# A change to a kernel

A Trainium2 kernel in raw Bass. Each change is traced through the code before it is run; then its result is given, and at the end why.

## The inputs

The reference program's inputs, by name, type and shape:

~~~text
dense_ctx: float32 [512, 16]
ids: int32 [512, 26]
tbl_0: float32 [12500, 32]
tbl_1: float32 [12500, 32]
tbl_2: float32 [1000, 32]
tbl_3: float32 [125000, 32]
tbl_4: float32 [12500, 32]
tbl_5: float32 [125000, 32]
tbl_6: float32 [1000, 32]
tbl_7: float32 [1000, 32]
tbl_8: float32 [12500, 32]
tbl_9: float32 [1000, 32]
tbl_10: float32 [1250, 32]
tbl_11: float32 [12500, 32]
tbl_12: float32 [125000, 32]
tbl_13: float32 [125000, 32]
tbl_14: float32 [1250, 32]
tbl_15: float32 [125000, 32]
tbl_16: float32 [1000, 32]
tbl_17: float32 [12500, 32]
tbl_18: float32 [1250, 32]
tbl_19: float32 [125000, 32]
tbl_20: float32 [12500, 32]
tbl_21: float32 [1250, 32]
tbl_22: float32 [125000, 32]
tbl_23: float32 [1250, 32]
tbl_24: float32 [1250, 32]
tbl_25: float32 [1250, 32]
W_top1: float32 [272, 512]
b_top1: float32 [512]
W_top2: float32 [512, 256]
b_top2: float32 [256]
W_top3: float32 [256, 1]
L0_rec_W1: float32 [128, 26, 26]
L0_rec_b1: float32 [128]
L0_rec_W2: float32 [128, 128, 26]
L0_rec_b2: float32 [128]
~~~

## The kernel

This version passes the check below. Parts that the changes do not touch are left out, as marked.

~~~python
from contextlib import ExitStack
import numpy as np
import concourse.bass as bass
from concourse import mybir
F32 = mybir.dt.float32
I32 = mybir.dt.int32
ALU = mybir.AluOpType
ACT = mybir.ActivationFunctionType
P = 128
EMB = 32
FIELDS = 26
HALF = FIELDS // 2
SHIFTS = HALF // 2 + 1
WRAP = SHIFTS - 1
HPAIR = HALF * SHIFTS
PAIRS = 2 * HPAIR + 1
C1 = PAIRS - P
C, D = (0, 5), (5, 6)
JLOW = 11
def inside(group, first):
    f0, size = group
    rows = []
    for d in range(size):
        rows.append((first, f0, d, size - d))
        first += size - d
    return rows
PC = inside(C, HPAIR)
PD = inside(D, PC[-1][0] + 1)
PONE = PD[-1][0] + 1
PCD = PONE + 1
# ... lines 31 to 33 left out
ONE = FIELDS
JW = FIELDS + 1
J1 = JW - JLOW
H = 128
BATCH = 512
TILES = BATCH // P
QUADS = 4
GROUPS = P // QUADS
GSTEP = 8
STEPS = GROUPS // GSTEP
GBANK = 4
NBANK = GBANK * QUADS
NSTEP = GSTEP * QUADS
GPROD = 4
PRODS = GROUPS // GPROD
COL_A = P + 64
COL_B = COL_A + HALF
PCOLS = COL_B + HALF + WRAP
M1 = 64 + HALF
CROSS = HALF * HALF
GRAM = J1 // 2
GSLOTS = 4
BANDS = [(64, 0, 4, 0), (96, 4, 4, 0), (0, 8, 3, 1), (32, 11, 2, 1)]
K1 = 96 + HALF
ORDER = [2, 6, 7, 9, 0, 1, 3, 4, 5, 8, 10, 11, 12, 16, 23, 24, 25, 13, 14, 15, 17, 18, 19, 20, 21, 22]
PARTS = [(0, 13, COL_A, 4), (13, 23, COL_B, 17), (23, 26, COL_B + 10, 23)]
LATE_PART = 2
BURST = 3
SMALL = [0, 1, 2, 3, 13, 14, 15, 16]
CHUNKS = [8, 8, 8, 8, 8, 10, 10, 10]
MAXC = max(CHUNKS)
SPLACE = [EMB * sum(CHUNKS[:e]) for e in range(len(SMALL) + 1)]
PICKS = [(0, 2), (2, 4), (4, 5), (5, 6), (6, 7), (7, 8)]
CROWS = P
CBITS = 7
NEEDS = [2, 6, 6]
WARM = 16
FILL = 16
D_CTX = 16
N_TOP1 = 512
N_TOP2 = 256
MT1 = N_TOP1 // P
MT2 = N_TOP2 // P
RING = [0, 1, 2, 3, 4, 5]
SETUP = [("fold", j, 2) for j in range(0, FIELDS, 2)]
SETUP += [("ctA", x, min(3, HALF - x)) for x in range(0, HALF, 3)]
SETUP += [("ctB", x, min(3, HALF - x)) for x in range(0, HALF, 3)]
SETUP += [("v0", j, min(4, FIELDS - j)) for j in range(HALF, FIELDS, 4)]
SETUP += [("v1", x, min(4, J1 - 1 - x)) for x in range(0, J1 - 1, 4)]
SETUP += [("v0", j, min(4, HALF - j)) for j in range(0, HALF, 4)]
DONE = {kind: q + 1 for q, (kind, first, n) in enumerate(SETUP)}
FOLDS = DONE["fold"]
HIGH = DONE["ctB"] + 4
HOME = [RING[q % len(RING)] for q in range(DONE["ctB"])] + [0, 1, 2, 0] + [3, 4, 5, 7] + [0, 1, 2, 0]
FREE = [max([p + 1 for p in range(q) if HOME[p] == HOME[q]], default=0) for q in range(len(SETUP))]
BEHIND = {6: 0, 8: 1, FOLDS - 1: 2, FOLDS: 3, FOLDS + 1: 4, FOLDS + 2: 5}
def dlrm_tower(nc, io, tables, out):
    with ExitStack() as ctx:
        def sb(name, shape, dt=F32):
            return ctx.enter_context(nc.sbuf_tensor(name, shape, dt))
        def sem(name):
            return ctx.enter_context(nc.semaphore(name))
        w1p = sb("w1p", [P, 2, PAIRS + 2 * CROSS])
        w1t = sb("w1t", [P, 2, 1 + GSLOTS, H])
        w2t = sb("w2t", [P, FIELDS, H])
        wt1 = sb("wt1", [P, 2, N_TOP1])
        wt1c = sb("wt1c", [D_CTX, N_TOP1])
        wt2 = sb("wt2", [P, MT1, N_TOP2])
        vec = sb("vec", [P, 9])
        dctx = sb("dctx", [D_CTX, BATCH])
        ident = sb("ident", [P, P])
        quad = sb("quad", [P, QUADS])
        b2x32 = sb("b2x32", [P, 1])
        w1s = sb("w1s", [P, PAIRS + 2 * CROSS])
        z1w = sb("z1w", [P, 1 + GSLOTS, H])
# ... lines 109 to 111 left out
        v1 = sb("v1", [P, GRAM, H])
        idx = sb("idx", [P, TILES, FIELDS], I32)
        idb = sb("idb", [P, TILES, len(SMALL) * P], I32)
# ... lines 115 to 127 left out
        t0 = sb("t0", [P, JW, P])
        t1 = sb("t1", [P, GRAM + GSLOTS, P])
        z = [sb(f"z{i}", [P, P]) for i in range(2)]
        h1 = sb("h1", [P, MT1, P])
        ones = h1[:, 0, :]
        h2 = sb("h2", [P, MT2, P])
        y = sb("y", [1, BATCH])
        bank = [ctx.enter_context(nc.psum_tensor(f"bank{i}", [P, 512], F32)) for i in range(8)]
        Z1, Z2 = bank[2], bank[1]
        L1 = [bank[3], bank[4], bank[5], bank[0]]
        L2, L3 = bank[1:3], bank[3]
        factor = bank[6][:, 0:GROUPS * HALF].rearrange("p (g f) -> p g f", f=HALF)
        def home(q):
            return bank[HOME[q]]
        def arrive(t, pick):
            return bank[6 + pick % 2] if t == 0 else bank[7]
        s_idx = [sem(f"s_idx{i}") for i in range(2)]
        s_got = [[sem(f"s_got{t}_{part}") for part in range(3)] for t in range(TILES)]
        s_w1p, s_w1t, s_vec, s_wt, s_small = (sem(n) for n in ("s_w1p", "s_w1t", "s_vec", "s_wt", "s_small"))
        s_idb = [sem(f"s_idb{i}") for i in range(2)]
        s_w2 = [sem(f"s_w2{i}") for i in range(2)]
        s_iota = sem("s_iota")
        s_oh = sem("s_oh")
        s_ch = sem("s_ch")
        s_em = sem("s_em")
        s_pick = sem("s_pick")
        s_sum = sem("s_sum")
        s_diag = sem("s_diag")
        s_late = sem("s_late")
        s_ident = sem("s_ident")
        s_w1s = sem("s_w1s")
        s_z1w = sem("s_z1w")
        s_pad = sem("s_pad")
        s_dv = sem("s_dv")
        s_cross = sem("s_cross")
        s_su = sem("s_su")
        s_sf = sem("s_sf")
# ... lines 165 to 168 left out
        s_pb = sem("s_pb")
        s_m0 = sem("s_m0")
        s_m1 = sem("s_m1")
        s_e0 = sem("s_e0")
        s_e1 = sem("s_e1")
        s_eg = sem("s_eg")
# ... lines 175 to 180 left out
        s_l2 = sem("s_l2")
        s_h2 = sem("s_h2")
        s_l3 = sem("s_l3")
        s_y = sem("s_y")
        s_out = sem("s_out")
        block = ctx.enter_context(nc.Block())
        @block.sync
        def _(sp):
            sp.dma_start(idx[:, 0, :], io["ids"][:, 0, :]).then_inc(s_idx[0], 16)
            sp.dma_start(w1p[:], io["w1p"]).then_inc(s_w1p, 16)
            sp.dma_start(w2t[:, 0:HALF, :], io["w2t"][:, 0:HALF, :]).then_inc(s_w2[0], 16)
            sp.dma_start(small[:], io["small"]).then_inc(s_small, 16)
            sp.dma_start(wt1[:], io["W_top1"][0:2 * H, :].rearrange("(c p) n -> p c n", p=P)).then_inc(s_wt, 16)
            sp.dma_start(wt1c[:], io["W_top1"][2 * H:2 * H + D_CTX, :]).then_inc(s_wt, 16)
            sp.dma_start(wt2[:], io["W_top2"].rearrange("(c p) n -> p c n", p=P)).then_inc(s_wt, 16)
            sp.wait_ge(s_y, TILES)
            sp.dma_start(out.rearrange("(o b) c -> o (b c)", o=1), y[:]).then_inc(s_out, 16)
            sp.wait_ge(s_out, 16)
        @block.gpsimd
        def _(pool):
            nc.gpsimd.memset(ones, 1.0).then_inc(s_ident, 1)
            pool.wait_ge(s_ident, 1)
            nc.gpsimd.affine_select(out=ident[:], in_=ones, compare_op=ALU.is_equal, fill=0.0, base=0,
                                    pattern=[[-1, P]], channel_multiplier=1).then_inc(s_ident, 1)
            nc.gpsimd.iota(place_of[:], pattern=[[0, 1]], base=0, channel_multiplier=1).then_inc(s_iota, 1)
            nc.gpsimd.iota(chunk_no[:], pattern=[[1, MAXC]], base=0, channel_multiplier=0).then_inc(s_iota, 1)
            for t in range(TILES):
                if t < 2:
                    pool.wait_ge(s_idx[t], 16)
                for part, (_, f1, _, g0) in enumerate(PARTS):
                    for f in range(g0, f1):
                        if f > g0 and (f - g0) % BURST == 0:
                            pool.wait_ge(s_got[t][part], 16 * (f - g0))
                        pool.indirect_dma_start(
                            rows[t][:, f, :], None, tables[f],
                            bass.IndirectOffsetOnAxis(ap=idx[:, t, f:f + 1], axis=0)).then_inc(s_got[t][part], 16)
                    pool.wait_ge(s_got[t][part], 16 * (f1 - g0))
        @block.tensor
        def _(pe):
            pe.wait_ge(s_ident, 2)
            for _ in range(WARM):
                nc.tensor.matmul(bank[7][:, 0:P], ident[:], ident[:], start=True, stop=True)
            def look_up(t, pick):
                e0, e1 = PICKS[pick]
                ps = arrive(t, pick)
                if pick == 0:
                    pe.wait_ge(s_oh, t + 1)
                if t == 0:
                    if pick == 0:
                        pe.wait_ge(s_small, 16)
                    if pick >= 2:
                        pe.wait_ge(s_pick, pick - 1)
                else:
                    pe.wait_ge(s_pick, t * len(PICKS) + pick)
                for e in range(e0, e1):
                    c = slice(SPLACE[e] - SPLACE[e0], SPLACE[e + 1] - SPLACE[e0])
                    mm = nc.tensor.matmul(ps[:, c], onehot[:, t % 2, e * P:(e + 1) * P],
                                          small[:, SPLACE[e]:SPLACE[e + 1]], start=True, stop=True)
                mm.then_inc(s_em, 1)
            def make(q):
                kind, x0, n = SETUP[q]
                ps = home(q)
                if FREE[q]:
                    pe.wait_ge(s_sf, FREE[q])
                if kind == "fold":
                    if x0 == 0:
                        pe.wait_ge(s_w1s, 1)
                        pe.wait_ge(s_w2[0], 16)
                    if x0 + n > HALF:
                        pe.wait_ge(s_w2[1], 16)
                    for i in range(n):
                        mm = nc.tensor.matmul(ps[:, i * PAIRS:(i + 1) * PAIRS], w2t[:, x0 + i, :], w1s[:, 0:PAIRS],
                                              start=True, stop=True)
                elif kind in ("ctA", "ctB"):
                    lo, c0 = (0, PAIRS) if kind == "ctA" else (HALF, PAIRS + CROSS)
                    for i in range(n):
                        mm = nc.tensor.matmul(ps[:, i * CROSS:(i + 1) * CROSS], w2t[:, lo + x0 + i, :],
                                              w1s[:, c0:c0 + CROSS], start=True, stop=True)
                elif kind == "v0":
                    if x0 in (0, HALF):
                        pe.wait_ge(s_cross, 2 if x0 else 3)
                    for i in range(n):
                        mm = nc.tensor.transpose(ps[:, i * H:(i + 1) * H], folded[:, x0 + i, 0:P], ident[:])
                elif kind == "v1":
                    if HOME[q] == 7:
                        pe.wait_ge(s_pick, len(PICKS))
                    for i in range(n):
                        mm = nc.tensor.transpose(ps[0:C1, i * H:(i + 1) * H], folded[:, JLOW + x0 + i, P:PAIRS], ident[:])
                mm.then_inc(s_su, 1)
            def step(t, s):
                b0 = 3 * (s % 2)
                if s == 0:
                    pe.wait_ge(s_pa, t + 1)
                    pe.wait_ge(s_diag, (t + 1) * LATE_PART)
                    pe.wait_ge(s_late, t + 1)
                if s == 1:
                    if t:
                        pe.wait_ge(s_y, t)
                    else:
                        pe.wait_ge(s_sf, DONE["v1"])
                if s >= 2:
                    pe.wait_ge(s_e0, t * STEPS + s - 1)
                for g in range(GSTEP):
                    G = s * GSTEP + g
                    if G % GPROD == 0:
                        pe.wait_ge(s_pb, t * PRODS + G // GPROD + 1)
                    m0 = bank[b0 + g // GBANK][:].rearrange("p (g r j) -> p g r j", g=GBANK, r=QUADS)
                    mm = nc.tensor.matmul(m0[:, g % GBANK, :, 0:JW], prod[:, G, 0:P], diag[:, G, :, :], start=True, stop=True)
                mm.then_inc(s_m0, 1)
                if s >= 2:
                    pe.wait_ge(s_e1, t * STEPS + s - 1)
                    pe.wait_ge(s_eg, t * STEPS + s - 1)
                for g in range(GSTEP):
                    G = s * GSTEP + g
                    m1 = bank[b0 + 2][0:M1, :].rearrange("p (g r j) -> p g r j", g=GSTEP, r=QUADS)
                    mm = nc.tensor.matmul(m1[:, g], prod[:, G, P:P + M1], diag[:, G, :, JLOW:], start=True, stop=True)
                mm.then_inc(s_m1, 1)
            def z2_low(j0, j1):
                for j in range(j0, j1):
                    nc.tensor.matmul(Z2[:, 0:P], v0[:, j, :], t0[:, j, :], start=j == 0, stop=False)
            def z2_high(t):
                for j in range(HALF, FIELDS):
                    nc.tensor.matmul(Z2[:, 0:P], v0[:, j, :], t0[:, j, :], start=False, stop=False)
                pe.wait_ge(s_e1, (t + 1) * STEPS)
                for x in range(GRAM):
                    k = slice(0, C1 if x == GRAM - 1 else 64 + C1)
                    mm = nc.tensor.matmul(Z2[:, 0:P], v1[k, x, :], t1[k, x, :], start=False, stop=x == GRAM - 1)
                mm.then_inc(s_z2, 1)
            def z1():
                nc.tensor.matmul(Z1[:, 0:P], z1w[:, 0, :], t0[:, ONE, :], start=True, stop=False)
                for x in range(GSLOTS):
                    mm = nc.tensor.matmul(Z1[:, 0:P], z1w[0:K1, 1 + x, :], t1[0:K1, GRAM + x, :], start=False,
                                          stop=x == GSLOTS - 1)
                mm.then_inc(s_z1, 1)
            def chunk(m):
                return slice(m * P, (m + 1) * P)
            def layer1(t):
                for m in range(MT1):
                    if m == MT1 - 1:
                        pe.wait_ge(s_z2s, t + 1)
                    nc.tensor.matmul(L1[m][:, 0:P], wt1c[:, chunk(m)], dctx[:, t * P:(t + 1) * P], start=True, stop=False)
                for m in range(MT1):
                    nc.tensor.matmul(L1[m][:, 0:P], wt1[:, 1, chunk(m)], z[1][:], start=False, stop=False)
                pe.wait_ge(s_z1s, t + 1)
                for m in range(MT1):
                    mm = nc.tensor.matmul(L1[m][:, 0:P], wt1[:, 0, chunk(m)], z[0][:], start=False, stop=True)
                    mm.then_inc(s_l1, 1)
            def layer2(t):
                for c in range(MT1):
                    pe.wait_ge(s_h1, t * MT1 + c + 1)
                    for m in range(MT2):
                        mm = nc.tensor.matmul(L2[m][:, 0:P], wt2[:, c, chunk(m)], h1[:, c, :], start=c == 0,
                                              stop=c == MT1 - 1)
                        if c == MT1 - 1:
                            mm.then_inc(s_l2, 1)
            def layer3(t):
                for c in range(MT2):
                    pe.wait_ge(s_h2, t * MT2 + c + 1)
                    mm = nc.tensor.matmul(L3[0:1, 0:P], vec[:, 7 + c:8 + c], h2[:, c, :], start=c == 0, stop=c == MT2 - 1)
                mm.then_inc(s_l3, 1)
            for q in range(DONE["ctB"]):
                make(q)
                if q in BEHIND:
                    look_up(0, BEHIND[q])
            pe.wait_ge(s_sf, FREE[DONE["ctB"]])
            for _ in range(FILL):
                nc.tensor.matmul(bank[0][:, 0:P], ident[:], ident[:], start=True, stop=True)
            for q in range(DONE["ctB"], DONE["v1"]):
                make(q)
            pe.wait_ge(s_sf, HIGH)
            pe.wait_ge(s_pad, 1)
            for t in range(TILES):
                more = t < TILES - 1
                for s in range(STEPS):
                    step(t, s)
                    if more:
                        if s == 0 and t == 0:
                            pe.wait_ge(s_sf, DONE["v1"])
                        look_up(t + 1, s)
                if t == 0:
                    pe.wait_ge(s_e0, STEPS - 1)
                    pe.wait_ge(s_e1, STEPS - 1)
                    pe.wait_ge(s_eg, STEPS - 1)
                    for q in range(DONE["v1"], len(SETUP)):
                        make(q)
                    pe.wait_ge(s_sf, len(SETUP))
                    pe.wait_ge(s_vec, 32)
                    pe.wait_ge(s_wt, 48)
                pe.wait_ge(s_e0, (t + 1) * STEPS)
                z2_low(0, 6)
                if more:
                    look_up(t + 1, 4)
                z2_low(6, HALF)
                if more:
                    look_up(t + 1, 5)
                z2_high(t)
                if t == 0:
                    pe.wait_ge(s_z1w, 1)
                pe.wait_ge(s_eg, (t + 1) * STEPS)
                z1()
                layer1(t)
                layer2(t)
                layer3(t)
        @block.scalar
        def _(act):
            act.dma_start(idb[:, 0, :], on_all(io["idt"], 0, 1)).then_inc(s_idb[0], 16)
            act.dma_start(w2t[:, HALF:FIELDS, :], io["w2t"][:, HALF:FIELDS, :]).then_inc(s_w2[1], 16)
            act.dma_start(idx[:, 1:TILES, :], io["ids"][:, 1:TILES, :]).then_inc(s_idx[1], 16)
            act.dma_start(vec[:], io["vec"]).then_inc(s_vec, 16)
            act.dma_start(w1t[:], io["w1t"]).then_inc(s_w1t, 16)
            act.dma_start(dctx[:], io["dctx"]).then_inc(s_vec, 16)
            act.dma_start(idb[:, 1:TILES, :].rearrange("p t n -> p (t n)"),
                          on_all(io["idt"], 1, TILES - 1)).then_inc(s_idb[1], 16)
            def take(q):
                kind, x0, n = SETUP[q]
                ps = home(q)
                act.wait_ge(s_su, q + 1)
                if kind == "fold":
                    ins = nc.scalar.copy(folded[:, x0:x0 + n, :],
                                         ps[:, 0:n * PAIRS].rearrange("p (j q) -> p j q", q=PAIRS))
                elif kind in ("ctA", "ctB"):
                    ins = nc.scalar.copy(ct[kind == "ctB"][:, x0:x0 + n, :, :].rearrange("p x b a -> p (x b a)"),
                                         ps[:, 0:n * CROSS])
                elif kind == "v0":
                    ins = nc.scalar.copy(v0[:, x0:x0 + n, :], ps[:, 0:n * H].rearrange("p (j h) -> p j h", h=H))
                elif kind == "v1":
                    if x0 == 0:
                        act.wait_ge(s_pad, 1)
                    src = ps[0:C1, 0:n * H].rearrange("p (j h) -> p j h", h=H)
                    slot = x0 // 2
                    ins = nc.scalar.copy(v1[0:C1, slot:slot + (n + 1) // 2, :], src[:, 0:n:2, :])
                    if n > 1:
                        ins = nc.scalar.copy(v1[64:64 + C1, slot:slot + n // 2, :], src[:, 1:n:2, :])
                ins.then_inc(s_sf, 1)
            def evict(t):
                for s in range(STEPS):
                    b0 = 3 * (s % 2)
                    act.wait_ge(s_m0, t * STEPS + s + 1)
                    if s == 0 and t:
                        act.wait_ge(s_z1, t)
                    n0 = s * NSTEP
                    for b in range(GSTEP // GBANK):
                        src = bank[b0 + b][:].rearrange("p (n j) -> p j n", n=NBANK)[:, 0:JW]
                        n = n0 + b * NBANK
                        ins = nc.scalar.copy(t0[:, :, n:n + NBANK], src)
                    ins.then_inc(s_e0, 1)
                    act.wait_ge(s_m1, t * STEPS + s + 1)
                    def low(p0, p, slots, js):
                        src = bank[b0 + 2][0:p, :].rearrange("p (n j) -> p j n", n=NSTEP)[:, js]
                        dst = t1[p0:p0 + p, slots, n0:n0 + NSTEP]
                        return nc.scalar.copy(dst, src)
                    low(0, C1, slice(0, GRAM), slice(0, J1, 2))
                    low(64, C1, slice(0, GRAM - 1), slice(1, J1 - 1, 2))
                    low(0, C1, slice(GRAM, GRAM + 1), slice(J1 - 1, J1)).then_inc(s_e1, 1)
            def spread(t, part, rs=range(QUADS)):
                f0, f1, col, _ = PARTS[part]
                if rs[0] == 0:
                    act.wait_ge(s_turn[part], t + 1)
                for r in rs:
                    ins = nc.scalar.activation(diag[:, :, r, f0:f1], prod[:, :, col:col + f1 - f0], ACT.Identity,
                                               scale=quad[:, r:r + 1])
                if rs[-1] == QUADS - 1:
                    ins.then_inc(s_diag, 1)
            def relu1(t):
                for m in range(MT1):
                    act.wait_ge(s_l1, t * MT1 + m + 1)
                    nc.scalar.activation(h1[:, m, :], L1[m][:, 0:P], ACT.Relu, bias=vec[:, 1 + m:2 + m]).then_inc(s_h1, 1)
            def relu2(t):
                for m in range(MT2):
                    act.wait_ge(s_l2, t * MT2 + m + 1)
                    nc.scalar.activation(h2[:, m, :], L2[m][:, 0:P], ACT.Relu, bias=vec[:, 5 + m:6 + m]).then_inc(s_h2, 1)
            def copy_y(t):
                act.wait_ge(s_l3, t + 1)
                nc.scalar.copy(y[0:1, t * P:(t + 1) * P].rearrange("p (r g) -> p r g", r=QUADS),
                               L3[0:1, 0:P].rearrange("p (g r) -> p r g", r=QUADS)).then_inc(s_y, 1)
            for q in range(DONE["ctB"]):
                take(q)
            spread(0, 0)
            for q in range(DONE["ctB"], HIGH):
                take(q)
            spread(0, 1)
            for q in range(HIGH, DONE["v1"]):
                take(q)
            for t in range(TILES):
                evict(t)
                if t == 0:
                    for q in range(DONE["v1"], len(SETUP)):
                        take(q)
                    act.wait_ge(s_vec, 32)
                if t < TILES - 1:
                    spread(t + 1, 0)
                act.wait_ge(s_z2, t + 1)
                nc.scalar.activation(z[1][:], Z2[:, 0:P], ACT.Identity, bias=b2x32[:, 0:1]).then_inc(s_z2s, 1)
                act.wait_ge(s_z1, t + 1)
                nc.scalar.copy(z[0][:], Z1[:, 0:P]).then_inc(s_z1s, 1)
                relu1(t)
                if t < TILES - 1:
                    spread(t + 1, 1, range(0, 3))
                relu2(t)
                if t < TILES - 1:
                    spread(t + 1, 1, range(3, QUADS))
                copy_y(t)
        @block.vector
        def _(dve):
            chain = [0]
            def link(ins):
                chain[0] += 1
                ins.then_inc(s_dv, 1)
            def linked():
                dve.wait_ge(s_dv, chain[0])
            link(nc.vector.memset(prod[:, :, PAIRS:COL_A], 0.0))
            link(nc.vector.memset(prod[:, :, PONE], 1.0))
            link(nc.vector.memset(quad[:], 0.0))
            link(nc.vector.memset(diag[:, :, :, PARTS[LATE_PART][0]:JW], 0.0))
            link(nc.vector.memset(v1[32:64, :, :], 0.0))
            linked()
            for r in range(QUADS):
                nc.vector.memset(quad[32 * r:32 * r + 32, r:r + 1], 1.0)
                link(nc.vector.memset(diag[32 * r:32 * r + 32, :, r, ONE], 1.0))
            def one_hot(t):
                if t < 2:
                    dve.wait_ge(s_idb[t], 16)
                link(nc.vector.tensor_scalar(idb[:, t, :], idb[:, t, :], CROWS - 1, None, ALU.bitwise_and))
                linked()
                nc.vector.tensor_scalar(onehot[:, t % 2, :], idb[:, t, :], placef_of[:, 0:1], None,
                                        ALU.is_equal).then_inc(s_oh, 1)
            dve.wait_ge(s_iota, 2)
            link(nc.vector.tensor_copy(placef_of[:], place_of[:]))
            link(nc.vector.tensor_copy(chunkf[:], chunk_no[:]))
            linked()
            dve.wait_ge(s_w1p, 16)
            nc.vector.tensor_tensor(w1s[:], w1p[:, 0, :], w1p[:, 1, :], ALU.add).then_inc(s_w1s, 1)
            one_hot(0)
            dve.wait_ge(s_idx[0], 16)
            dve.wait_ge(s_idx[1], 16)
            link(nc.vector.tensor_scalar(part_of[:], idx[:], CBITS, None, ALU.logical_shift_right))
            linked()
            link(nc.vector.tensor_copy(partf[:], part_of[:]))
            linked()
            for e0, f0 in ((0, 0), (4, HALF)):
                ins = nc.vector.tensor_tensor(chosen[:, :, e0:e0 + 4, :],
                                              with_dims(partf[:, 0, f0:f0 + 1], (FIELDS, TILES), (1, 4), (0, MAXC)),
                                              with_dims(chunkf[:], (0, TILES), (0, 4), (1, MAXC)), ALU.is_equal)
            ins.then_inc(s_ch, 1)
            link(nc.vector.memset(t1[:, GRAM:GRAM + GSLOTS, :], 0.0))
            link(nc.vector.memset(t1[32:64, 0:GRAM, :], 0.0))
            dve.wait_ge(s_vec, 32)
            nc.vector.tensor_scalar(b2x32[:], vec[:, 0:1], float(EMB), None, ALU.mult).then_inc(s_pad, 1)
            dve.wait_ge(s_w1t, 16)
            nc.vector.tensor_tensor(z1w[:], w1t[:, 0, :, :], w1t[:, 1, :, :], ALU.add).then_inc(s_z1w, 1)
            def pick(t, i):
                e0, e1 = PICKS[i]
                n, cs = e1 - e0, CHUNKS[e0]
                width = n * EMB * cs
                if t == 0 and i == 0:
                    dve.wait_ge(s_ch, 1)
                dve.wait_ge(s_em, t * len(PICKS) + i + 1)
                if t or i:
                    dve.wait_ge(s_sum, t * len(PICKS) + i)
                nc.vector.tensor_tensor(
                    picked[:, 0:width].rearrange("p (f k c) -> p f k c", f=n, c=cs),
                    arrive(t, i)[:, 0:width].rearrange("p (f k c) -> p f k c", f=n, c=cs),
                    with_dims(chosen[:, t, e0, 0:1], (MAXC, n), (0, EMB), (1, cs)), ALU.mult).then_inc(s_pick, 1)
                dve.wait_ge(s_pick, t * len(PICKS) + i + 1)
                nc.vector.tensor_reduce(rows[t][:, SMALL[e0]:SMALL[e0] + n, :],
                                        picked[:, 0:width].rearrange("p (f k c) -> p f k c", f=n, c=cs),
                                        mybir.AxisListType.X, ALU.add).then_inc(s_sum, 1)
            def fields_in(t, part):
                f0, f1, col, g0 = PARTS[part]
                n = f1 - f0
                dve.wait_ge(s_got[t][part], 16 * (f1 - g0))
                dve.wait_ge(s_sum, t * len(PICKS) + NEEDS[part])
                nc.vector.transpose(prod[:, :, col:col + n].rearrange("p g f -> p f g"),
                                    rows[t][:, f0:f1, :]).then_inc(s_turn[part], 1)
                dve.wait_ge(s_turn[part], t + 1)
                if part == 1:
                    dve.wait_ge(s_pa, t + 1)
                first = f0 % HALF
                nc.vector.tensor_copy(factor[:, :, first:first + n], prod[:, :, col:col + n]).then_inc(s_fac, 1)
                if part == LATE_PART:
                    for r in range(QUADS):
                        q = slice(32 * r, 32 * r + 32)
                        ins = nc.vector.tensor_copy(diag[q, :, r, f0:f1], prod[q, :, col:col + n])
                    ins.then_inc(s_late, 1)
            def half_a(t):
                if t:
                    dve.wait_ge(s_m1, t * STEPS)
                fields_in(t, 0)
                dve.wait_ge(s_fac, t * len(PARTS) + 1)
                products_a(nc.vector, prod, factor).then_inc(s_pa, 1)
            def half_b(t):
                fields_in(t, 1)
                nc.vector.tensor_copy(prod[:, :, COL_B + HALF:COL_B + HALF + WRAP],
                                      prod[:, :, COL_B:COL_B + WRAP]).then_inc(s_dup, 1)
                fields_in(t, 2)
                dve.wait_ge(s_dup, t + 1)
                dve.wait_ge(s_fac, (t + 1) * len(PARTS))
                for s in range(PRODS):
                    products_b(nc.vector, prod, factor, s * GPROD, GPROD).then_inc(s_pb, 1)
            def bands(t, s):
                if t and s == 0:
                    dve.wait_ge(s_z1, t)
                m1 = bank[3 * (s % 2) + 2]
                dve.wait_ge(s_m1, t * STEPS + s + 1)
                n = slice(s * NSTEP, (s + 1) * NSTEP)
                for p0, b, nb, slot in BANDS:
                    ins = nc.vector.tensor_copy(
                        t1[p0:p0 + HALF, GRAM + slot:GRAM + slot + nb, n],
                        m1[64:64 + HALF, :].rearrange(
                            "p (n j) -> p j n", n=NSTEP)[:, HALF - JLOW + b:HALF - JLOW + b + nb])
                ins.then_inc(s_eg, 1)
            def add(terms, second, last):
                if second:
                    linked()
                for dest, *term in terms:
                    if term[second] is not None:
                        ins = nc.vector.tensor_tensor(dest, dest, term[second], ALU.add)
                if last:
                    ins.then_inc(s_cross, 1)
                else:
                    link(ins)
            linked()
            for i in range(len(PICKS)):
                pick(0, i)
            half_a(0)
            dve.wait_ge(s_sf, DONE["fold"])
            low = low_terms(folded)
            add(low, 0, False)
            add(low, 1, True)
            dve.wait_ge(s_sf, DONE["ctA"])
            cross = cross_a(folded, ct[0])
            add(cross, 0, False)
            add(cross, 1, True)
            half_b(0)
            dve.wait_ge(s_sf, DONE["ctB"])
            cross = cross_b(folded, ct[1])
            for t in range(TILES):
                more = t < TILES - 1
                if more:
                    one_hot(t + 1)
                for s in range(STEPS):
                    bands(t, s)
                    if more:
                        pick(t + 1, s)
                    if t == 0 and s < 2:
                        add(cross, s, s == 1)
                if more:
                    for i in range(STEPS, len(PICKS)):
                        pick(t + 1, i)
                    half_a(t + 1)
                    half_b(t + 1)
def on_all(ids, t, n):
    return bass.AP(tensor=ids.tensor, offset=ids.offset + t * len(SMALL) * P, ap=[[0, P], [1, n * len(SMALL) * P]])
def with_dims(ap, *dims):
    return bass.AP(tensor=ap.tensor, offset=ap.offset, ap=[list(ap.ap[0])] + [list(d) for d in dims])
def weight(folded, j, pair, *dims):
    return with_dims(folded[:, j, pair:pair + 1], *[(dj * PAIRS + dp, n) for dj, dp, n in dims])
def low_terms(folded):
    terms = []
    nd = D[1]
    for col, o, d, n in PC:
        terms.append((weight(folded, D[0], col, (1, 0, nd), (0, 1, n)),
                      weight(folded, o + d, PCD + o * nd, (0, 1, nd), (1, nd, n)),
                      weight(folded, o, PCD + (o + d) * nd, (0, 1, nd), (1, nd, n)) if d else None))
    for col, o, d, n in PD:
        terms.append((weight(folded, 0, col, (1, 0, C[1]), (0, 1, n)),
                      weight(folded, o + d, PCD, (0, nd, C[1]), (1, 1, n)),
                      weight(folded, o, PCD + d, (0, nd, C[1]), (1, 1, n)) if d else None))
    e_src = (0, P12 - P11, 2)
    e_dst = (1, 0, 2)
    for col, o, d, n in PC + PD:
        terms.append((weight(folded, JLOW, col, e_dst, (0, 1, n)),
                      weight(folded, o + d, P11 + o, e_src, (1, 1, n)),
                      weight(folded, o, P11 + o + d, e_src, (1, 1, n)) if d else None))
    terms.append((weight(folded, JLOW, PCD, e_dst, (0, nd, C[1]), (0, 1, nd)),
                  weight(folded, D[0], P11, e_src, (0, 1, C[1]), (1, 0, nd)),
                  weight(folded, 0, P11 + D[0], e_src, (1, 0, C[1]), (0, 1, nd))))
    terms.append((weight(folded, JLOW, P11, e_dst, (0, 1, JLOW)),
                  weight(folded, 0, P11 + JLOW, e_src, (1, 0, JLOW)), None))
    terms.append((weight(folded, JLOW + 1, P12, (0, 1, JLOW)),
                  weight(folded, 0, P12 + JLOW + 1, (1, 0, JLOW)), None))
    return terms
def crossed(ct, x, a, *dims):
    return with_dims(ct[:, x, 0, a:a + 1], (HALF, HALF), *[(dx * HALF * HALF + da, n) for dx, da, n in dims])
def cross_a(folded, ct):
    def dest(col, *dims):
        return weight(folded, HALF, col, (1, 0, HALF), *dims)
    terms = []
    for col, o, d, n in PC + PD:
        terms.append((dest(col, (0, 1, n)), crossed(ct, o + d, o, (1, 1, n)),
                      crossed(ct, o, o + d, (1, 1, n)) if d else None))
    terms.append((dest(PCD, (0, D[1], C[1]), (0, 1, D[1])),
                  crossed(ct, D[0], 0, (0, 1, C[1]), (1, 0, D[1])),
                  crossed(ct, 0, D[0], (1, 0, C[1]), (0, 1, D[1]))))
    for x, col in ((JLOW, P11), (JLOW + 1, P12)):
        terms.append((dest(col, (0, 1, x + 1)), crossed(ct, x, 0, (0, 1, x + 1)), None))
        terms.append((dest(col, (0, 1, x)), None, crossed(ct, 0, x, (1, 0, x))))
    return terms
def cross_b(folded, ct):
    terms = []
    for d in range(SHIFTS):
        for i, n, up in ((0, HALF - d, d), (HALF - d, d, d - HALF)):
            if n:
                terms.append((weight(folded, 0, d * HALF + i, (1, 0, HALF), (0, 1, n)),
                              crossed(ct, i + up, i, (1, 1, n)), crossed(ct, i, i + up, (1, 1, n)) if d else None))
    return terms
def products_a(eng, prod, factor):
    def field(f, n=1):
        return prod[:, :, COL_A + f:COL_A + f + n]
    for col, o, d, n in PC + PD:
        eng.tensor_tensor(prod[:, :, col:col + n], factor[:, :, o:o + n], field(o + d, n), ALU.mult)
    eng.tensor_tensor(prod[:, :, PCD:P11].rearrange("p g (c d) -> p g c d", d=D[1]),
                      with_dims(factor[:, :, C[0]:], (HALF, GROUPS), (1, C[1]), (0, D[1])),
                      with_dims(field(D[0]), (PCOLS, GROUPS), (0, C[1]), (1, D[1])), ALU.mult)
    for x, col in ((JLOW, P11), (JLOW + 1, P12)):
        ins = eng.tensor_tensor(prod[:, :, col:col + x + 1], factor[:, :, 0:x + 1],
                                with_dims(field(x), (PCOLS, GROUPS), (0, x + 1)), ALU.mult)
    return ins
def products_b(eng, prod, factor, g0, groups):
    dst = prod[:, g0:g0 + groups, 0:HPAIR].rearrange("p g (d i) -> p g d i", i=HALF)
    left = with_dims(factor[:, g0:g0 + groups, :], (HALF, groups), (0, SHIFTS), (1, HALF))
    right = with_dims(prod[:, g0:g0 + groups, COL_B:COL_B + HALF], (PCOLS, groups), (1, SHIFTS), (1, HALF))
    return eng.tensor_tensor(dst, left, right, ALU.mult)
# ... lines 704 to 721 left out
    ids = f["ids"][:, ORDER]
# ... lines 723 to 729 left out
    w1p = np.zeros((P, 2, PAIRS + 2 * CROSS), np.float32)
# ... lines 731 to 743 left out
    w1t = np.zeros((P, 2, 1 + GSLOTS, H), np.float32)
# ... lines 745 to 750 left out
    vec = np.concatenate([f["L0_rec_b2"].reshape(1, P), f["b_top1"].reshape(MT1, P), f["b_top2"].reshape(MT2, P),
                          f["W_top3"].reshape(MT2, P)]).T
# ... lines 753 to 764 left out
def kernel(**inputs):
# ... lines 766 to 771 left out
    for name, a in laid.items():
        a = np.ascontiguousarray(a)
        arrays[f"in_{name}_dram"] = a
        aps[name] = nc.dram_tensor(f"in_{name}_dram", a.shape, mybir.dt.from_np(a.dtype), kind="ExternalInput").ap()
    out = nc.dram_tensor("out_0_dram", (BATCH, 1), F32, kind="ExternalOutput").ap()
# ... lines 777 to 780 left out
~~~

## The check

Each version is built for the chip and then run in the instruction-level simulator with its race detector on. The run must end, and the outputs must be finite and agree with the reference within bounds. A version can fail by a data race, a semaphore race, a deadlock, NaN or inf, wrong values, a read of memory that it has not written, or a refusal by the build. The simulator fills memory that was never written with NaN and refuses most reads of bytes that still belong to an earlier tile. The race detector takes semaphore waits and drains, with what follows from them, as order. Queue order serves between TensorE's matmuls and transposes, except in the row-tile case below; on another engine it does not order a compute instruction's write after an earlier compute instruction's read, whatever the distance. It also counts as data races, when nothing orders them, two engines on one PSUM bank and 32-partition quadrant, reads included; two matmuls from different row tiles of one tiling mode into one bank and quadrant; and two Pool instructions in which different Q7 cores both read or both write the same 16 partitions, the cores being counted from each operand's start partition. A wait on an engine's compute instruction covers its earlier compute instructions. Most reads of SBUF or PSUM bytes last written under another tensor's name are refused, padding included.

## Change 1, to the kernel above

~~~diff
--- before.py
+++ after.py
@@ -58,7 +58,7 @@
 ORDER = [2, 6, 7, 9, 0, 1, 3, 4, 5, 8, 10, 11, 12, 16, 23, 24, 25, 13, 14, 15, 17, 18, 19, 20, 21, 22]
 PARTS = [(0, 13, COL_A, 4), (13, 23, COL_B, 17), (23, 26, COL_B + 10, 23)]
 LATE_PART = 2
-BURST = 3
+PAUSES = [(0, 8), (0, 12), (1, 20), (2, 25)]
 SMALL = [0, 1, 2, 3, 13, 14, 15, 16]
 CHUNKS = [8, 8, 8, 8, 8, 10, 10, 10]
 MAXC = max(CHUNKS)
@@ -75,6 +75,7 @@
 MT1 = N_TOP1 // P
 MT2 = N_TOP2 // P
 RING = [0, 1, 2, 3, 4, 5]
+W2PARTS = [(0, 6), (6, 14), (14, 26)]
 SETUP = [("fold", j, 2) for j in range(0, FIELDS, 2)]
 SETUP += [("ctA", x, min(3, HALF - x)) for x in range(0, HALF, 3)]
 SETUP += [("ctB", x, min(3, HALF - x)) for x in range(0, HALF, 3)]
@@ -84,9 +85,9 @@
 DONE = {kind: q + 1 for q, (kind, first, n) in enumerate(SETUP)}
 FOLDS = DONE["fold"]
 HIGH = DONE["ctB"] + 4
-HOME = [RING[q % len(RING)] for q in range(DONE["ctB"])] + [0, 1, 2, 0] + [3, 4, 5, 7] + [0, 1, 2, 0]
+HOME = [RING[q % len(RING)] for q in range(DONE["ctB"])] + [0, 1, 2, 0] + [3, 4, 5, 7] + [6, 7, 6, 7]
 FREE = [max([p + 1 for p in range(q) if HOME[p] == HOME[q]], default=0) for q in range(len(SETUP))]
-BEHIND = {6: 0, 8: 1, FOLDS - 1: 2, FOLDS: 3, FOLDS + 1: 4, FOLDS + 2: 5}
+BEHIND = {10: 0, 12: 1, FOLDS: 2, FOLDS + 1: 3, FOLDS + 2: 4, FOLDS + 3: 5}
 def dlrm_tower(nc, io, tables, out):
     with ExitStack() as ctx:
         def sb(name, shape, dt=F32):
@@ -140,12 +141,12 @@
         def home(q):
             return bank[HOME[q]]
         def arrive(t, pick):
-            return bank[6 + pick % 2] if t == 0 else bank[7]
-        s_idx = [sem(f"s_idx{i}") for i in range(2)]
+            return bank[6 + pick % 2] if t < 2 else bank[7]
+        s_idx = sem("s_idx")
         s_got = [[sem(f"s_got{t}_{part}") for part in range(3)] for t in range(TILES)]
         s_w1p, s_w1t, s_vec, s_wt, s_small = (sem(n) for n in ("s_w1p", "s_w1t", "s_vec", "s_wt", "s_small"))
         s_idb = [sem(f"s_idb{i}") for i in range(2)]
-        s_w2 = [sem(f"s_w2{i}") for i in range(2)]
+        s_w2 = [sem(f"s_w2{i}") for i in range(len(W2PARTS))]
         s_iota = sem("s_iota")
         s_oh = sem("s_oh")
         s_ch = sem("s_ch")
@@ -186,9 +187,9 @@
         block = ctx.enter_context(nc.Block())
         @block.sync
         def _(sp):
-            sp.dma_start(idx[:, 0, :], io["ids"][:, 0, :]).then_inc(s_idx[0], 16)
+            sp.dma_start(idx[:], io["ids"]).then_inc(s_idx, 16)
             sp.dma_start(w1p[:], io["w1p"]).then_inc(s_w1p, 16)
-            sp.dma_start(w2t[:, 0:HALF, :], io["w2t"][:, 0:HALF, :]).then_inc(s_w2[0], 16)
+            sp.dma_start(idb[:, 0, :], on_all(io["idt"], 0, 1)).then_inc(s_idb[0], 16)
             sp.dma_start(small[:], io["small"]).then_inc(s_small, 16)
             sp.dma_start(wt1[:], io["W_top1"][0:2 * H, :].rearrange("(c p) n -> p c n", p=P)).then_inc(s_wt, 16)
             sp.dma_start(wt1c[:], io["W_top1"][2 * H:2 * H + D_CTX, :]).then_inc(s_wt, 16)
@@ -204,17 +205,17 @@
                                     pattern=[[-1, P]], channel_multiplier=1).then_inc(s_ident, 1)
             nc.gpsimd.iota(place_of[:], pattern=[[0, 1]], base=0, channel_multiplier=1).then_inc(s_iota, 1)
             nc.gpsimd.iota(chunk_no[:], pattern=[[1, MAXC]], base=0, channel_multiplier=0).then_inc(s_iota, 1)
+            pool.wait_ge(s_idx, 16)
             for t in range(TILES):
-                if t < 2:
-                    pool.wait_ge(s_idx[t], 16)
                 for part, (_, f1, _, g0) in enumerate(PARTS):
                     for f in range(g0, f1):
-                        if f > g0 and (f - g0) % BURST == 0:
-                            pool.wait_ge(s_got[t][part], 16 * (f - g0))
                         pool.indirect_dma_start(
                             rows[t][:, f, :], None, tables[f],
                             bass.IndirectOffsetOnAxis(ap=idx[:, t, f:f + 1], axis=0)).then_inc(s_got[t][part], 16)
-                    pool.wait_ge(s_got[t][part], 16 * (f1 - g0))
+                        if (part, f) in PAUSES:
+                            if part == 2:
+                                pool.wait_ge(s_got[t][1], 16 * (PARTS[1][1] - PARTS[1][3]))
+                            pool.wait_ge(s_got[t][part], 16 * (f + 1 - g0))
         @block.tensor
         def _(pe):
             pe.wait_ge(s_ident, 2)
@@ -225,11 +226,13 @@
                 ps = arrive(t, pick)
                 if pick == 0:
                     pe.wait_ge(s_oh, t + 1)
-                if t == 0:
-                    if pick == 0:
-                        pe.wait_ge(s_small, 16)
-                    if pick >= 2:
-                        pe.wait_ge(s_pick, pick - 1)
+                if t == 0 and pick == 0:
+                    pe.wait_ge(s_small, 16)
+                if t == 1 and pick < 2:
+                    pe.wait_ge(s_sf, len(SETUP))
+                if t < 2:
+                    if t or pick >= 2:
+                        pe.wait_ge(s_pick, t * len(PICKS) + pick - 1)
                 else:
                     pe.wait_ge(s_pick, t * len(PICKS) + pick)
                 for e in range(e0, e1):
@@ -245,9 +248,9 @@
                 if kind == "fold":
                     if x0 == 0:
                         pe.wait_ge(s_w1s, 1)
-                        pe.wait_ge(s_w2[0], 16)
-                    if x0 + n > HALF:
-                        pe.wait_ge(s_w2[1], 16)
+                    for i, (j0, j1) in enumerate(W2PARTS):
+                        if x0 == j0:
+                            pe.wait_ge(s_w2[i], 16)
                     for i in range(n):
                         mm = nc.tensor.matmul(ps[:, i * PAIRS:(i + 1) * PAIRS], w2t[:, x0 + i, :], w1s[:, 0:PAIRS],
                                               start=True, stop=True)
@@ -259,10 +262,12 @@
                 elif kind == "v0":
                     if x0 in (0, HALF):
                         pe.wait_ge(s_cross, 2 if x0 else 3)
+                    if x0 == 0:
+                        pe.wait_ge(s_pb, PRODS)
                     for i in range(n):
                         mm = nc.tensor.transpose(ps[:, i * H:(i + 1) * H], folded[:, x0 + i, 0:P], ident[:])
                 elif kind == "v1":
-                    if HOME[q] == 7:
+                    if HOME[q] >= 6:
                         pe.wait_ge(s_pick, len(PICKS))
                     for i in range(n):
                         mm = nc.tensor.transpose(ps[0:C1, i * H:(i + 1) * H], folded[:, JLOW + x0 + i, P:PAIRS], ident[:])
@@ -284,6 +289,8 @@
                     G = s * GSTEP + g
                     if G % GPROD == 0:
                         pe.wait_ge(s_pb, t * PRODS + G // GPROD + 1)
+                    if t and s == 0 and g == GBANK:
+                        pe.wait_ge(s_h2, t * MT2)
                     m0 = bank[b0 + g // GBANK][:].rearrange("p (g r j) -> p g r j", g=GBANK, r=QUADS)
                     mm = nc.tensor.matmul(m0[:, g % GBANK, :, 0:JW], prod[:, G, 0:P], diag[:, G, :, :], start=True, stop=True)
                 mm.then_inc(s_m0, 1)
@@ -353,39 +360,44 @@
                 more = t < TILES - 1
                 for s in range(STEPS):
                     step(t, s)
-                    if more:
-                        if s == 0 and t == 0:
-                            pe.wait_ge(s_sf, DONE["v1"])
+                    if t and s == 0:
+                        layer3(t - 1)
+                    if t and more:
                         look_up(t + 1, s)
+                    if t == 0 and s in (1, 2):
+                        for q in range(DONE["v1"] + 2 * s - 2, DONE["v1"] + 2 * s):
+                            make(q)
+                pe.wait_ge(s_e0, (t + 1) * STEPS)
                 if t == 0:
-                    pe.wait_ge(s_e0, STEPS - 1)
-                    pe.wait_ge(s_e1, STEPS - 1)
-                    pe.wait_ge(s_eg, STEPS - 1)
-                    for q in range(DONE["v1"], len(SETUP)):
-                        make(q)
-                    pe.wait_ge(s_sf, len(SETUP))
+                    look_up(1, 0)
+                    look_up(1, 1)
                     pe.wait_ge(s_vec, 32)
                     pe.wait_ge(s_wt, 48)
-                pe.wait_ge(s_e0, (t + 1) * STEPS)
                 z2_low(0, 6)
-                if more:
+                if t == 0:
+                    look_up(1, 2)
+                elif more:
                     look_up(t + 1, 4)
                 z2_low(6, HALF)
-                if more:
+                if t == 0:
+                    look_up(1, 3)
+                elif more:
                     look_up(t + 1, 5)
                 z2_high(t)
                 if t == 0:
+                    look_up(1, 4)
                     pe.wait_ge(s_z1w, 1)
                 pe.wait_ge(s_eg, (t + 1) * STEPS)
                 z1()
+                if t == 0:
+                    look_up(1, 5)
                 layer1(t)
                 layer2(t)
-                layer3(t)
+            layer3(TILES - 1)
         @block.scalar
         def _(act):
-            act.dma_start(idb[:, 0, :], on_all(io["idt"], 0, 1)).then_inc(s_idb[0], 16)
-            act.dma_start(w2t[:, HALF:FIELDS, :], io["w2t"][:, HALF:FIELDS, :]).then_inc(s_w2[1], 16)
-            act.dma_start(idx[:, 1:TILES, :], io["ids"][:, 1:TILES, :]).then_inc(s_idx[1], 16)
+            for i, (j0, j1) in enumerate(W2PARTS):
+                act.dma_start(w2t[:, j0:j1, :], io["w2t"][:, j0:j1, :]).then_inc(s_w2[i], 16)
             act.dma_start(vec[:], io["vec"]).then_inc(s_vec, 16)
             act.dma_start(w1t[:], io["w1t"]).then_inc(s_w1t, 16)
             act.dma_start(dctx[:], io["dctx"]).then_inc(s_vec, 16)
@@ -424,6 +436,8 @@
                         n = n0 + b * NBANK
                         ins = nc.scalar.copy(t0[:, :, n:n + NBANK], src)
                     ins.then_inc(s_e0, 1)
+                    if s == 0 and t:
+                        copy_y(t - 1)
                     act.wait_ge(s_m1, t * STEPS + s + 1)
                     def low(p0, p, slots, js):
                         src = bank[b0 + 2][0:p, :].rearrange("p (n j) -> p j n", n=NSTEP)[:, js]
@@ -432,6 +446,9 @@
                     low(0, C1, slice(0, GRAM), slice(0, J1, 2))
                     low(64, C1, slice(0, GRAM - 1), slice(1, J1 - 1, 2))
                     low(0, C1, slice(GRAM, GRAM + 1), slice(J1 - 1, J1)).then_inc(s_e1, 1)
+                    if t == 0 and s in (1, 2):
+                        for q in range(DONE["v1"] + 2 * s - 2, DONE["v1"] + 2 * s):
+                            take(q)
             def spread(t, part, rs=range(QUADS)):
                 f0, f1, col, _ = PARTS[part]
                 if rs[0] == 0:
@@ -464,8 +481,6 @@
             for t in range(TILES):
                 evict(t)
                 if t == 0:
-                    for q in range(DONE["v1"], len(SETUP)):
-                        take(q)
                     act.wait_ge(s_vec, 32)
                 if t < TILES - 1:
                     spread(t + 1, 0)
@@ -475,11 +490,11 @@
                 nc.scalar.copy(z[0][:], Z1[:, 0:P]).then_inc(s_z1s, 1)
                 relu1(t)
                 if t < TILES - 1:
-                    spread(t + 1, 1, range(0, 3))
+                    spread(t + 1, 1, range(0, 2))
                 relu2(t)
                 if t < TILES - 1:
-                    spread(t + 1, 1, range(3, QUADS))
-                copy_y(t)
+                    spread(t + 1, 1, range(2, QUADS))
+            copy_y(TILES - 1)
         @block.vector
         def _(dve):
             chain = [0]
@@ -504,30 +519,25 @@
                 linked()
                 nc.vector.tensor_scalar(onehot[:, t % 2, :], idb[:, t, :], placef_of[:, 0:1], None,
                                         ALU.is_equal).then_inc(s_oh, 1)
+            link(nc.vector.memset(t1[:, GRAM:GRAM + GSLOTS, :], 0.0))
+            link(nc.vector.memset(t1[32:64, 0:GRAM, :], 0.0))
             dve.wait_ge(s_iota, 2)
             link(nc.vector.tensor_copy(placef_of[:], place_of[:]))
             link(nc.vector.tensor_copy(chunkf[:], chunk_no[:]))
             linked()
-            dve.wait_ge(s_w1p, 16)
-            nc.vector.tensor_tensor(w1s[:], w1p[:, 0, :], w1p[:, 1, :], ALU.add).then_inc(s_w1s, 1)
-            one_hot(0)
-            dve.wait_ge(s_idx[0], 16)
-            dve.wait_ge(s_idx[1], 16)
+            dve.wait_ge(s_idx, 16)
             link(nc.vector.tensor_scalar(part_of[:], idx[:], CBITS, None, ALU.logical_shift_right))
             linked()
             link(nc.vector.tensor_copy(partf[:], part_of[:]))
+            dve.wait_ge(s_w1p, 16)
+            nc.vector.tensor_tensor(w1s[:], w1p[:, 0, :], w1p[:, 1, :], ALU.add).then_inc(s_w1s, 1)
             linked()
             for e0, f0 in ((0, 0), (4, HALF)):
                 ins = nc.vector.tensor_tensor(chosen[:, :, e0:e0 + 4, :],
                                               with_dims(partf[:, 0, f0:f0 + 1], (FIELDS, TILES), (1, 4), (0, MAXC)),
                                               with_dims(chunkf[:], (0, TILES), (0, 4), (1, MAXC)), ALU.is_equal)
             ins.then_inc(s_ch, 1)
-            link(nc.vector.memset(t1[:, GRAM:GRAM + GSLOTS, :], 0.0))
-            link(nc.vector.memset(t1[32:64, 0:GRAM, :], 0.0))
-            dve.wait_ge(s_vec, 32)
-            nc.vector.tensor_scalar(b2x32[:], vec[:, 0:1], float(EMB), None, ALU.mult).then_inc(s_pad, 1)
-            dve.wait_ge(s_w1t, 16)
-            nc.vector.tensor_tensor(z1w[:], w1t[:, 0, :, :], w1t[:, 1, :, :], ALU.add).then_inc(s_z1w, 1)
+            one_hot(0)
             def pick(t, i):
                 e0, e1 = PICKS[i]
                 n, cs = e1 - e0, CHUNKS[e0]
@@ -602,7 +612,10 @@
             linked()
             for i in range(len(PICKS)):
                 pick(0, i)
-            half_a(0)
+            dve.wait_ge(s_vec, 32)
+            nc.vector.tensor_scalar(b2x32[:], vec[:, 0:1], float(EMB), None, ALU.mult).then_inc(s_pad, 1)
+            dve.wait_ge(s_w1t, 16)
+            nc.vector.tensor_tensor(z1w[:], w1t[:, 0, :, :], w1t[:, 1, :, :], ALU.add).then_inc(s_z1w, 1)
             dve.wait_ge(s_sf, DONE["fold"])
             low = low_terms(folded)
             add(low, 0, False)
@@ -611,10 +624,22 @@
             cross = cross_a(folded, ct[0])
             add(cross, 0, False)
             add(cross, 1, True)
+            half_a(0)
             half_b(0)
             dve.wait_ge(s_sf, DONE["ctB"])
             cross = cross_b(folded, ct[1])
-            for t in range(TILES):
+            add(cross, 0, False)
+            bands(0, 0)
+            add(cross, 1, True)
+            bands(0, 1)
+            one_hot(1)
+            bands(0, 2)
+            bands(0, 3)
+            for i in range(len(PICKS)):
+                pick(1, i)
+            half_a(1)
+            half_b(1)
+            for t in range(1, TILES):
                 more = t < TILES - 1
                 if more:
                     one_hot(t + 1)
@@ -622,8 +647,6 @@
                     bands(t, s)
                     if more:
                         pick(t + 1, s)
-                    if t == 0 and s < 2:
-                        add(cross, s, s == 1)
                 if more:
                     for i in range(STEPS, len(PICKS)):
                         pick(t + 1, i)
~~~

### Trace

1. The hunks, in diff order.
- `BURST` becomes `PAUSES`; the Pool gathers and `s_got` are touched.
- `W2PARTS` splits the `w2t` load into three, with three `s_w2` semaphores.
- `HOME` for the last four SETUP entries becomes banks 6,7,6,7; `BEHIND` moves the tile 0 look-ups later.
- `arrive` uses banks 6 and 7 for t<2; `s_idx` becomes one semaphore; `idb[:,0]` loads from SP.
- `look_up` and `make` get new waits; `step` waits on `s_h2` at g==4.
- PE: late makes follow steps 1 and 2, tile 1 look-ups spread over the z phase, `layer3(t-1)` goes after `step(t,0)`.
- ACT: takes move inside `evict`, `copy_y` moves into the next evict, the spread is split 2+2.
- DVE: t1 memsets come earlier, `s_pad` and `s_z1w` later, `half_a(0)` after cross_a, and the tile 0 loop is unrolled.

2. Constants. HPAIR=91, PAIRS=183, C1=55. SETUP holds folds q0-12, ctA 13-17, ctB 18-22, high v0 23-26, v1 27-30, low v0 31-34. So `DONE["v1"]`=31, HIGH=27 and the length is 35. FREE[31]=0 (no earlier home 6), FREE[32]=31, FREE[33]=32, FREE[34]=33.

3. Gathers. Part 0 issues f=4..8, five DMAs, then waits 16*5=80; f=9..12, then 144. Part 1 issues 17..20 and waits 64, then 21 and 22. Part 2 issues 23..25 and waits `s_got[t][1]` at 96, then `s_got[t][2]` at 48. Can a wait be met by a later DMA's partial increments? Each threshold equals everything issued on that semaphore so far, so no. DVE waits for full counts 144, 96, 48. At most five gathers are in flight (21..25) against three before. The Trainium skill (Debugging Trainium Hangs) names too many descriptors for the Pool carveout as a cause, but gives no number that five 128-row gathers would exceed. This stays a small risk.

4. Inputs. `w2t` parts start at 0, 6 and 14, all fold x0 values, so `x0 == j0` fires three times; fold x0=12 reads 12 and 13, inside (6,14). The ct makes follow all folds. `s_idx` reaches 16 from one DMA covering all of `idx`; Pool and DVE both wait on it.

5. DVE start. `partf` is linked, then w1s, then `linked()`, then `chosen`; `placef_of` was linked before `one_hot(0)`. The t1 memsets precede the first `linked()`. Does ACT order its t1 writes after them? `take(27)` waits `s_pad`, a later DVE instruction, which covers them. `b2x32` is under the same wait, and `z1w` has PE's `s_z1w`.

6. Tile 0 look-ups. After q=10 `look_up(0,0)` waits `s_oh`>=1 and `s_small`; after q=13 pick 2 waits `s_pick`>=1, bank 6 free. DVE picks run before its wait on `s_sf`>=13, and ACT takes need only PE. No cycle. DVE then reaches `half_a(0)` after `s_sf`>=18; ACT takes all 23 entries before `spread(0,0)`, so it never blocks those counts. PE's make(23) waits `s_cross`>=2, which is posted before `half_a(0)`.

7. cross_b's first add now precedes `bands(0,0)`, so it can overlap the v1 transposes. Do they meet? The add writes `folded` j 0..12, columns 0..90; v1 reads j>=11 at columns 128..182, and high v0 reads j>=13. The bytes are disjoint. A comparable interleaving, ACT's `diag` 13:23 beside DVE's `diag` 23:26, is already in the code. The second add begins with `linked()`, which waits for the first.

8. Bank 6 under q=31 and 33. `factor` lives there. make(31) waits `s_cross`>=3 and `s_pb`>=8, so every products_b(0) has finished. The picks of tile 0 had finished by then too. DVE needs bank 6 next for `pick(1,0)`, behind `s_em`>=7. PE writes that look-up after `s_sf`>=35, when ACT has read banks 6 and 7. make(32) in bank 7 waits `s_sf`>=31, the take of q=30.

9. Could the late makes deadlock? PE: step(0,0), step(0,1), make 31 and 32. `s_cross` 3 needs DVE past `bands(0,0)`, which needs only `s_m1`>=1. ACT evicts s=0 and 1, then takes 31 and 32. PE step(0,2) needs e0, e1, eg at 1; make(33) needs `s_sf`>=32, make(34) needs 33. ACT takes them after evicting s=2. step(0,3) needs the counts at 2; DVE supplies eg from `bands(0,1)` before `one_hot(1)`. All advance.

10. The removed wait for `s_sf` 35 before z2. `look_up(1,0)` holds the same wait and precedes `z2_low(0,6)`, so v0 is complete. Z2 in bank 1 follows `s_e0`>=4; Z1 in bank 2 follows eg 4 and e1 4.

11. Tile 1 look-ups. Pick i waits `s_pick`>=5+i: 5, 6, 7, 8, 9, 10. Bank 6 for pick 0 was last read by pick(0,4), count 5. Pick 2 needs pick(1,0), which DVE reaches after `bands(0,3)`. Look-up 5 after z1 needs 10, pick(1,3) done. ACT waits in `spread(1,0)` for `half_a(1)`, which needs look-up 5; that comes before layer1's wait on `s_z2s`. The chain closes without a cycle. `half_a(1)` writes `factor` in bank 6 only after pick(1,4) has been waited for. look_up(2,0) in bank 7 waits `s_pick`>=12.

12. layer3 deferred. Before, its `s_h2` wait freed L2 banks 1 and 2 for the next step. Now step(t,0) writes bank 0 for g 0..3, whose L1[3] reader was waited for by layer2's `s_h1`. At g==4 `pe.wait_ge(s_h2, t * MT2)` comes before the first bank 1 write, and bank 2 is later still. Covered.

13. L3 is bank 3. layer3(t-1) follows layer2's waits on all `s_h1`, so relu1 has read bank 3. step(t,1) waits `s_y`>=t, and `copy_y(t-1)` comes in evict(t) after e0, waiting `s_l3`, which PE posts after step(t,0). Is `s_h2` reachable? relu2(t-1) follows the half spread(t,1), needing DVE `half_b(t)`, independent of relu2. h2 is rewritten only after `s_l2` of tile t, later than layer3(t-1) on PE. The last `layer3(3)` and `copy_y(3)` bring `s_y` to 4 for SP.

14. Later tiles: DVE pick(t+1,s) follows look_up(t+1,s); the onehot slot reused by `one_hot(2)` was last read by tile 0 look-ups, waited for through `s_em`. `s_diag` still increments once per part, at r=3, with the 2+2 split. P11, P12 and the layouts are partly left out and untouched by the diff.

15. No fault was met. The riskiest new access is PE's transpose into bank 6 over `factor`, closed by `pe.wait_ge(s_pb, PRODS)`; next is bank 1 in step(t,0), closed by the `s_h2` wait. The residual doubt is five gathers in flight. The forecast is that the version passes.

Verdict before the run: it passes the check (chance of passing: 86 in 100).

### Result

The version passed the check. It also gave the right result on a Trainium2 chip.

## Why change 1 passed

A near version deadlocked:

~~~text
DeadlockException: Deadlock detected!
simulate(): machine quiescent with 29 timeline(s) still parked — deadlock:
  core 0 I-1230: parked on SemWait { wait: SyncWait { sync_type: semaphore, id: 134, ant_name: Some("s_pad"), wait_mode: sem_ge_imm, wait_value: Some(1), wait_reg: None }, receive_overhead_ns: 8 }
  core 0 I-1668: parked on SemWait { wait: SyncWait { sync_type: semaphore, id: 147, ant_name: Some("s_m1"), wait_mode: sem_ge_imm, wait_value: Some(1), wait_reg: None }, receive_overhead_ns: 7 }
[cut]
~~~

From that version to this one:

~~~diff
--- before.py
+++ after.py
@@ -613,4 +613,8 @@
             for i in range(len(PICKS)):
                 pick(0, i)
+            dve.wait_ge(s_vec, 32)
+            nc.vector.tensor_scalar(b2x32[:], vec[:, 0:1], float(EMB), None, ALU.mult).then_inc(s_pad, 1)
+            dve.wait_ge(s_w1t, 16)
+            nc.vector.tensor_tensor(z1w[:], w1t[:, 0, :, :], w1t[:, 1, :, :], ALU.add).then_inc(s_z1w, 1)
             dve.wait_ge(s_sf, DONE["fold"])
             low = low_terms(folded)
~~~

The change removes from early in the DVE program the only `.then_inc(s_pad, 1)` and the only `.then_inc(s_z1w, 1)`, and puts both back after the tile 0 picks. That is where it could most easily have broken.

`s_pad` has two waiters. ACT waits in `take(27)` (`if x0 == 0: act.wait_ge(s_pad, 1)`), and PE waits with `pe.wait_ge(s_pad, 1)` just before the tile loop. DVE's `bands(0, 0)` waits for `s_m1`>=1, which PE posts only in `step(0, 0)`, after its `s_pad` wait. The increment must therefore exist and come before `bands(0, 0)` in DVE order. It does: `nc.vector.tensor_scalar(b2x32[:], ...).then_inc(s_pad, 1)` follows the tile 0 picks, whose look-ups PE issues before its `s_pad` wait, and beyond them waits only for `s_vec`>=32, from two ACT DMAs that wait for nothing.

The near version lacks exactly those four lines. Its message shows I-1230 parked on `s_pad`>=1, likely the ACT or the PE wait, and I-1668 on `s_m1`>=1, likely DVE in `bands(0, 0)`. With no `s_pad` increment, PE never issues a step. `s_z1w` would also have lacked its producer, but PE does not get that far.

The rule comes from the code and the message: a wait needs an increment that is reachable without that wait. The simulator and the chip run both passed for this version; the near version on a chip is not run.

The trace in hindsight. The forecast was right. Step 5 came closest: it names `take(27)`'s wait on `s_pad` and the DVE instruction that posts it, but it never follows PE's own `s_pad` wait, nor shows that the post comes before `bands(0, 0)`. Step 9 assumes that PE reaches `step(0,0)`.

Step 5 is false in "The t1 memsets precede the first `linked()`". The first `linked()` stands before the `quad` and `diag` loop; the memsets precede the one after `chunkf`. Its conclusion stands. Step 11 is false in "Bank 6 for pick 0 was last read by pick(0,4)": DVE's products read `factor` there later, and ACT's takes of entries 31 and 33 read it after that. The `s_sf`>=35 wait of step 8 covers those reads.

The chip run settles the doubt over five gathers in flight for the inputs run. Step 14 set the left-out layouts aside as untouched.

To carry over. When a block that posts semaphores is moved within an engine's program, find every waiter of each one. Check that the moved increment still exists and precedes any wait on that engine which depends on those waiters.
